# A change to a kernel

A Trainium2 kernel in raw Bass. Each change is traced through the code before it is run; then its result is given, and at the end why.

## The inputs

From the reference program:

~~~python
kernel_name = 'mk_gnn_preln_d4_gnn_r8_49b0ad'
~~~

The reference program's inputs, by name, type and shape:

~~~text
x: float32 [6250, 128]
src: int32 [206250]
dst: int32 [206250]
edge_attr_3: float32 [206250, 3]
edge_weight: float32 [206250]
L0_gnn_W: float32 [128, 128]
L0_gnn_attn_l: float32 [4, 32]
L0_gnn_attn_r: float32 [4, 32]
L0_gnn_bias: float32 [128]
L0_gnn_Wo: float32 [128, 128]
L0_gnn_bo: float32 [128]
L0_gnn_gamma: float32 [128]
L0_gnn_beta: float32 [128]
L1_gnn_weight: float32 [128, 128]
L1_gnn_lin1_w: float32 [128, 128]
L1_gnn_lin1_b: float32 [128]
L1_gnn_lin2_w: float32 [128, 128]
L1_gnn_lin2_b: float32 [128]
L2_gnn_W_up0: float32 [32, 32]
L2_gnn_W_up1: float32 [32, 32]
L2_gnn_mlp_w0: float32 [8, 64]
L2_gnn_mlp_b0: float32 [64]
L2_gnn_mlp_w1: float32 [64, 64]
L2_gnn_mlp_b1: float32 [64]
L2_gnn_mlp_w2: float32 [64, 128]
L2_gnn_mlp_b2: float32 [128]
L2_gnn_W_out0: float32 [64, 32]
L2_gnn_W_out1: float32 [64, 32]
L3_gnn_W: float32 [128, 128]
L3_gnn_bias: float32 [128]
L3_gnn_ln_gamma: float32 [128]
L3_gnn_ln_beta: float32 [128]
~~~

## The kernel

This version passes the check below. Parts that the changes do not touch are left out, as marked.

~~~python
import concourse.bass as bass
from concourse import mybir
from contextlib import ExitStack
import numpy as np
F32, BF16, I32 = mybir.dt.float32, mybir.dt.bfloat16, mybir.dt.int32
ALU = mybir.AluOpType
ACT = mybir.ActivationFunctionType
AX = mybir.AxisListType.X
P = 128
N = 6250
E = 206250
C = 128
H, F = 4, 32
NB = 8
HID = 64
TN = (N + P - 1) // P
NPAD = (TN + 1) * P
TG = 7
U = 4
B0 = 32
PIECE = 8
T = 51 * B0
GROUPS = T // U
# ... lines 24 to 30 stand in the diff
EPS = 1e-5
CI, CJ, CT, CP, CR, CN, C1, CO, CZ, CEND = 0, 128, 256, 384, 385, 386, 387, 388, 516, 645
MARKS = 6 * P
TP = 102
HEADW = B0 + 1
ROWM = 4 * H * HEADW + 4 * B0
# ... lines 37 to 50 left out
        self.eng, self.sem, self.done, self.step, self.per = eng, sem, 0, None, 0
# ... lines 52 to 84 left out
        step(n, n // slots, n % slots)
def uses(total, slots, r):
    return (total - r + slots - 1) // slots
def build(nc, a, out):
# ... lines 89 to 95 stand in the diff
    table3 = dram("table3", [NPAD, C])
    sums1 = [dram(f"sums1_{i}", [NPAD, W1]) for i in range(COPIES)]
    src_f = dram("src_f", [T, P])
    rel_f = dram("rel_f", [T, P])
    edge_marks = dram("edge_marks", [T, MARKS])
    tile_marks = dram("tile_marks", [BATCHES, ROWM])
    basis = dram("basis", [GROUPS * 2 * NB, 2 * P])
    used_sems = []
    with ctx:
        def clear_semaphores():
            with nc.Block() as block:
                @block.gpsimd
                def _(pool):
                    for each in used_sems:
                        pool.sem_clear(each)
            used_sems.clear()
        def alloc(stack):
            def sb(name, shape, dt=F32):
                return stack.enter_context(nc.sbuf_tensor(name, shape, dt))
            def ps(name, shape, dt=F32):
                return stack.enter_context(nc.psum_tensor(name, shape, dt))
            def one_sem(name):
                used_sems.append(stack.enter_context(nc.semaphore(name)))
                return used_sems[-1]
            def sem(name, n=None):
                return one_sem(name) if n is None else [one_sem(f"{name}{i}") for i in range(n)]
            return sb, ps, sem
        sb, _, _ = alloc(ctx)
# ... lines 124 to 129 stand in the diff
        X = sb("X", [P, TN, C])
        HN = sb("HN", [P, NPAD])
        ACC = sb("ACC", [P, 2, NPAD])
        SRC = sb("SRC", [P, T])
        REL = sb("REL", [P, T])
        DINV = sb("DINV", [P, TN])
        RSTD = sb("RSTD", [P, TN])
        D0 = sb("D0", [1, T], I32)
        ident = K[:, CI:CJ]
# ... lines 139 to 146 left out
        def windows(eng, tile):
            _, firsts = nc.values_load_multi_w_load_instructions(
                D0[0:1, bass.ds(tile, U)], engines=(eng.engine,), min_val=0, max_val=N,
                skip_runtime_bounds_check_because="a dst is a node number, and padding edges end at N")
# ... lines 151 to 261 stand in the diff
            with ExitStack() as st:
                sb, ps, sem = alloc(st)
                hnR = None if hn is not None else sb(f"hnR{L}", [P, 2, TG, C])
                turnedR = None if turned is not None else sb(f"turnedR{L}", [P, 2, TG * C])
                junk = sb(f"junk{L}", [P, TG, C])
                mean = sb(f"mean{L}", [P, TN])
                tiny = sb(f"tiny{L}", [P, 1])
                psT = ps(f"psT{L}", [P, 1 if project else 2, 8, C])
                psM = ps(f"psM{L}", [P, 8, C])
                s_chain, s_tiny, s_hn, s_sq, s_std, s_t, s_turned, s_prod, s_done, s_ones, s_out = (sem(f"{n}_j{L}") for n in (
                    "s_chain", "s_tiny", "s_hn", "s_sq", "s_std", "s_t", "s_turned", "s_prod", "s_done", "s_ones", "s_out"))
                def tiles(g):
                    return slice(g * TG, (g + 1) * TG)
                def centred(g):
# ... lines 276 to 279 left out
                with nc.Block() as block:
                    @block.sync
                    def _(sp):
                        load(sp)
                        if width > C:
                            sp.wait_ge(s_ones, 1)
                        for g in range(steps):
                            sp.wait_ge(s_done, g + 1)
                            sp.dma_start(table[g * TG * P:(g + 1) * TG * P, :].rearrange("(t p) c -> p t c", p=P), TAB[:, tiles(g), :]).then_inc(s_out, 16)
                        sp.dma_start(table[TN * P:NPAD, :], TAB[:, 0, :]).then_inc(s_out, 16)
                        sp.wait_ge(s_out, 16 * (steps + 1))
                    if pool is not None:
                        @block.gpsimd
                        def _(gpsimd):
                            pool(gpsimd)
# ... lines 295 to 343 left out
                    def _(pe):
                        def turn(g):
                            pe.wait_ge(s_hn, g + 1)
                            behind = g - (0 if project else 1)
                            if behind > 0:
                                pe.wait_ge(s_turned, behind)
                            for i in range(TG):
                                done = nc.tensor.transpose(psT[:, 0 if project else g % 2, i, :], centred(g)[:, i, :], ident)
                            done.then_inc(s_t, 1)
# ... lines 353 to 368 left out
                                products(g)
                        else:
                            turn(0)
                            for g in range(steps):
# ... lines 373 to 490 stand in the diff
            R = 3
            last = BATCHES - 1
            tail_tiles = EDGE_GROUPS * U - last * B0
            pieces = B0 // PIECE
# ... lines 495 to 500 left out
            target = sb("target0", [P, H, B0])
            hotT = sb("hotT0", [P, 2, PIECE, P], BF16)
            hots = [HN[:, 0:B0 * P].rearrange("p (t e) -> p t e", t=B0), spare[:, 0:B0 * P].rearrange("p (t e) -> p t e", t=B0)]
            marks = spare[:, B0 * P:B0 * P + R * MARKS].rearrange("p (r m) -> p r m", r=R)
            relB = [HN[:, (B0 + q * PIECE) * P:(B0 + (q + 1) * PIECE) * P] for q in range(2)] + [sb(f"relB0{q}", [P, PIECE * P])[:, :] for q in range(2, pieces)]
            rowm = sb("rowm0", [1, R, ROWM])
# ... lines 507 to 520 left out
            share = sb("share0", [1, H])
            spread = sb("spread0", [1, H, F])
            psE = ps("psE0", [P, 512])
            psS = ps("psS0", [R0, 512])
# ... lines 525 to 533 stand in the diff
            s_index = sem("s_index_e0", RI)
            s_erw, s_marks, s_rowm = (sem(n, R) for n in ("s_erw_e0", "s_marks_e0", "s_rowm_e0"))
            s_rel = sem("s_rel_e0", pieces)
            wide = H * HEADW
            def flatten(ap):
                return ap.rearrange("o h t -> o (h t)")
            with nc.Block() as block:
                @block.sync
                def _(sp):
                    def indices(n):
                        if n >= RI:
                            sp.wait_ge(s_rows[n % R], 16 * B0 * ((n - RI) // R + 1))
                        sp.dma_start(index[:, n % RI, :], a["src_batches"][n:n + 1, :, :].rearrange("b p t -> (b p) t")).then_inc(s_index[n % RI], 16)
                    def limbs(n):
                        r = n % R
                        if n >= R:
                            sp.wait_ge(s_turned, pieces * (n - R + 1))
                        for k in range(B0):
                            if k % U == 0:
                                firsts = windows(sp, n * B0 + k)
# ... lines 554 to 565 stand in the diff
                        if n + 2 < BATCHES:
                            indices(n + 2)
                        limbs(n)
                        flags(n)
                        if n % 8 == 7 and n // 8 < COPIES:
                            sp.dma_start(sums1[n // 8].rearrange("(t p) c -> p t c", p=P), K[:, CZ:CEND].unsqueeze(1).to_broadcast([P, NPAD // P, W1])).then_inc(s_clear, 16)
                    for r in range(RI):
                        sp.wait_ge(s_index[r], 16 * uses(BATCHES, RI, r))
                    for r in range(R):
                        sp.wait_ge(s_marks[r], 16 * H * uses(BATCHES, R, r))
                        sp.wait_ge(s_rowm[r], 16 * uses(BATCHES, R, r))
                        sp.wait_ge(s_erw[r], 16 * B0 * uses(BATCHES, R, r))
                @block.gpsimd
                def _(pool):
# ... lines 580 to 593 left out
                def _(act):
                    def fetch(n, q):
                        act.dma_start(relB[q], rel_f[n * B0 + q * PIECE:n * B0 + (q + 1) * PIECE, :].rearrange("t e -> (t e)").unsqueeze(0).to_broadcast([P, PIECE * P])).then_inc(s_rel[q], 16)
                    def one_hotsT(n, q):
                        act.wait_ge(s_rel[q], 16 * n + 16)
                        if n * pieces + q > 1:
                            act.wait_ge(s_turned, n * pieces + (q - 1))
                        nc.scalar.activation(relB[q], relB[q], ACT.Abs, bias=K[:, CN:CN + 1]).then_inc(s_abs, 1)
                        act.wait_ge(s_abs, n * pieces + (q + 1))
                        nc.scalar.activation(hotT[:, q % 2, :, :].rearrange("p t e -> p (t e)"), relB[q], ACT.Relu, bias=K[:, C1:C1 + 1], scale=-1.0).then_inc(s_hotT, 1)
                    def two(n, first):
                        if n < BATCHES:
                            for q in (first, first + 1):
                                one_hotsT(n, q)
                            if n + 1 < BATCHES:
# ... lines 609 to 616 stand in the diff
                    two(0, 2)
                    two(1, 0)
                    for n in range(BATCHES):
                        act.wait_ge(s_peak, n + 1)
                        nc.scalar.activation(decay[:, :], decay[:, :], ACT.Exp).then_inc(s_decay, 1)
                        act.wait_ge(s_shift, n + 1)
                        nc.scalar.activation(weight[:, :], weight[:, :], ACT.Exp).then_inc(s_exp, 1)
                        two(n + 1, 2)
                        two(n + 2, 0)
                    for q in range(pieces):
                        act.wait_ge(s_rel[q], 16 * BATCHES)
# ... lines 628 to 641 stand in the diff
                        cuts, keep, inF, inL, onF, onL = (marks[:, r, i * P:(i + 1) * P] for i in range(6))
                        cuts1 = marks[:, r, 1:P + 1]
                        cutF, keepF, cutB, keepB = (rowm[:, r, i * wide:(i + 1) * wide] for i in range(4))
                        linkF, joinF, linkB, joinB = (rowm[:, r, 4 * wide + i * B0:4 * wide + (i + 1) * B0].unsqueeze(1).to_broadcast([1, H, B0])
                                                      for i in range(4))
                        part = B0 // 4
                        for q in range(4):
                            done = one_hots(hots[s][:, q * part:(q + 1) * part, :], 4 * n + q)
                            if q == 3:
                                done.then_inc(s_hot, 1)
# ... lines 652 to 725 left out
                    for n in range(BATCHES):
                        chunk(n, lambda j: add(n - 1, j))
                    for j in range(J):
# ... lines 729 to 735 stand in the diff
                        r = n % R
                        if q == 0:
                            pe.wait_ge(s_erw[r], 16 * B0 * (n // R) + 16 * B0)
                        pe.wait_ge(s_hotT, n * pieces + (q + 1))
                        for k in range(q * PIECE, (q + 1) * PIECE):
                            done = nc.tensor.matmul(psE[:, k * 3 * H:(k + 1) * 3 * H], hotT[:, q % 2, k % PIECE, :], er[:, r, k, :], start=True, stop=True)
                        done.then_inc(s_turned, 1)
# ... lines 743 to 1262 left out
                        def _(sp):
                            sp.dma_start(index[:, :], a["src_cols"]).then_inc(s_index, 16)
                            def load(n, g, r):
                                sp.wait_ge(s_mid, n + 1)
                                sp.dma_start(base[:, r, :], basis[bass.ds(n * 2 * NB, 2 * NB), :]).then_inc(s_base[r], 16)
                            ring(sp, EDGE_GROUPS, R, load)
                            for r in range(R):
                                sp.wait_ge(s_base[r], 16 * uses(EDGE_GROUPS, R, r))
# ... lines 1271 to 1284 left out
                        def _(act):
                            def silus(n, g, r):
                                act.wait_ge(s_h0, n + 1)
                                nc.scalar.activation(h1[:, :], psA[:, 0, :], ACT.Silu, bias=b01[:, 0:1]).then_inc(s_h1, 1)
                                act.wait_ge(s_h1p, n + 1)
                                nc.scalar.activation(h2[:, r % 2, :], psA[:, 1, :], ACT.Silu, bias=b01[:, 1:2]).then_inc(s_h2, 1)
                            straight(EDGE_GROUPS, R, silus)
# ... lines 1292 to 1435 left out
                    def _(sp):
                        sp.dma_start(index[:, :], a["src_cols"]).then_inc(s_index, 16)
                        for i, name in enumerate(("bias", "ln_gamma", "ln_beta")):
                            sp.dma_start(rowsB[:, i, :], a["L3_gnn_" + name].unsqueeze(0).to_broadcast([P, C])).then_inc(s_rowsB, 16)
                        sp.wait_ge(s_index, 16)
# ... lines 1441 to 1495 left out
                    def _(pe):
                        def sums(n, g, r):
                            pe.wait_ge(s_hot, n + 1)
                            pe.wait_ge(s_rows[r], 16 * U * g + 16 * U)
                            for u in range(U):
                                pe.wait_ge(s_free, n * U + (u + 1))
                                nc.tensor.matmul(psS[:, u, 0:P], rows[:, r, u, :], hot[:, r % 2, u, :], start=True, stop=True).then_inc(s_sum, 1)
                        straight(EDGE_GROUPS, R, sums)
# ... lines 1504 to 1514 left out
                def tiles(g):
                    return slice(g * TG, (g + 1) * TG)
                with nc.Block() as block:
                    @block.sync
                    def _(sp):
                        for g in range(steps):
                            sp.wait_ge(s_sum, g + 1)
                            end = min((g + 1) * TG, TN - 1)
                            sp.dma_start(out[g * TG * P:end * P, :].rearrange("(t p) c -> p t c", p=P), X[:, g * TG:end, :]).then_inc(s_out, 16)
                        sp.dma_start(out[(TN - 1) * P:N, :], X[0:N - (TN - 1) * P, TN - 1, :]).then_inc(s_out, 16)
                        sp.wait_ge(s_out, 16 * (steps + 1))
                    @block.tensor
                    def _(pe):
                        for g in range(steps):
                            if g > 1:
                                pe.wait_ge(s_agg, g - 1)
                            for i in range(TG):
                                at = (g * TG + i) * P
                                done = nc.tensor.transpose(psT[:, g % 2, i, :], ACC[:, 0, at:at + P], ident)
                            done.then_inc(s_turn, 1)
# ... lines 1535 to 1615 left out
~~~

## The check

Each version is built for the chip and then run in the instruction-level simulator with its race detector on. The run must end, and the outputs must be finite and agree with the reference within bounds. A version can fail by a data race, a semaphore race, a deadlock, NaN or inf, wrong values, a read of memory that it has not written, or a refusal by the build. The simulator fills memory that was never written with NaN and refuses most reads of bytes that still belong to an earlier tile.

## Change 1, to the kernel above

~~~diff
--- before.py
+++ after.py
@@ -24,7 +24,7 @@
 EDGE_GROUPS = -(-E // (P * U))
 LOOP = -(-E // (P * U * 2))
 BATCHES = -(-E // (P * B0))
-W0 = 2 * H + C
+W0 = H + C
 W1 = C + 1
 COPIES = U
 BIG = 1e30
@@ -89,7 +89,7 @@
     ctx = ExitStack()
     def dram(name, shape, dt=F32):
         return nc.dram_tensor(name, shape, dt, kind="Internal").ap()
-    table0 = dram("table0", [NPAD, W0])
+    table0 = dram("table0", [TN * P, W0])
     limbs0 = dram("limbs0", [NPAD, 3 * H], BF16)
     table1 = dram("table1", [NPAD, W1])
     table2 = dram("table2", [NPAD, C])
@@ -124,6 +124,7 @@
         def pool_sems(name, n):
             return [ctx.enter_context(nc.semaphore(f"{name}{i}")) for i in range(n)]
         s_marked, s_clear = pool_sems("s_marked", 1)[0], pool_sems("s_clear", 1)[0]
+        s_ranked = pool_sems("s_ranked", 1)[0]
         gathered0, scattered1 = pool_sems("gathered0_", 3), pool_sems("scattered1_", U)
         gathered2, gathered3 = pool_sems("gathered2_", 4), pool_sems("gathered3_", 4)
         K = sb("K", [P, CEND])
@@ -151,111 +152,6 @@
             return firsts
         def flat(ap):
             return ap.rearrange("t e -> (t e)").rearrange("(p k) -> p k", p=P)
-        def node_stage(L, width, table, load, n_load, prepare, ones=0, extra=None, scale=None, clear=False, limbs=None):
-            with ExitStack() as st:
-                sb, ps, sem = alloc(st)
-                hn = HN[:, 0:TN * C].rearrange("p (t c) -> p t c", t=TN)
-                TAB = sb(f"TAB{L}", [P, TN, width + ones])
-                sq = TAB[:, :, 0:C]
-                WT = sb(f"WT{L}", [P, width])
-                WX = sb(f"WX{L}", [P, 2 * C])
-                mean = sb(f"mean{L}", [P, TN])
-                var = sb(f"var{L}", [P, TN])
-                turn = sb(f"turn{L}", [P, TG, C])
-                turned = sb(f"turned{L}", [P, TG, C])
-                psT = ps(f"psT{L}", [P, 8, C])
-                psM = ps(f"psM{L}", [P, 8, 2 * C])
-                s_w, s_chain, s_var, s_sqrt, s_rows, s_t, s_ht, s_prod, s_tab, s_done, s_ones, s_out = (sem(f"{n}_{L}") for n in (
-                    "s_w", "s_chain", "s_var", "s_sqrt", "s_rows", "s_t", "s_ht", "s_prod", "s_tab", "s_done", "s_ones", "s_out"))
-                s_clear, s_limbs = sem(f"s_clear_{L}"), sem(f"s_limbs_{L}")
-                if limbs is not None:
-                    LIMB = sb(f"LIMB{L}", [P, TN, 3, H], BF16)
-                    rest = sb(f"rest{L}", [P, TN, H])
-                steps = TN // TG
-                with nc.Block() as block:
-                    @block.sync
-                    def _(sp):
-                        if clear:
-                            sp.wait_ge(s_clear, 1)
-                        load(sp, WT, WX, s_w)
-                        sp.wait_ge(s_w, 16 * n_load)
-                        sp.wait_ge(s_done, steps)
-                        if ones:
-                            sp.wait_ge(s_ones, 1)
-                        sp.dma_start(table[0:TN * P, :].rearrange("(t p) c -> p t c", p=P), TAB[:, :, :]).then_inc(s_out, 16)
-                        sp.dma_start(table[TN * P:NPAD, :], TAB[:, 0, :]).then_inc(s_out, 16)
-                        if limbs is not None:
-                            sp.wait_ge(s_limbs, 1)
-                            sp.dma_start(limbs[0:TN * P, :].rearrange("(t p) c -> p t c", p=P), LIMB[:, :, :, :].rearrange("p t l h -> p t (l h)")).then_inc(s_out, 16)
-                            sp.dma_start(limbs[TN * P:NPAD, :], LIMB[:, 0, :, :].rearrange("p l h -> p (l h)")).then_inc(s_out, 16)
-                        sp.wait_ge(s_out, 32 if limbs is None else 64)
-                    @block.vector
-                    def _(dve):
-                        link = Chain(dve, s_chain)
-                        if clear:
-                            nc.vector.memset(WX[:, :], 0.0).then_inc(s_clear, 1)
-                        dve.wait_ge(s_w, 16 * n_load)
-                        prepare(link, WT, WX)
-                        link(nc.vector.reduce_sum(mean[:, :], X[:, :, :], axis=AX))
-                        link(nc.vector.tensor_scalar(mean[:, :], mean[:, :], 1.0 / C, None, ALU.mult))
-                        link(nc.vector.tensor_tensor(hn, X[:, :, :], mean[:, :].unsqueeze(2).to_broadcast([P, TN, C]), ALU.subtract))
-                        link(nc.vector.tensor_tensor(sq, hn, hn, ALU.mult))
-                        link(nc.vector.reduce_sum(var[:, :], sq, axis=AX))
-                        nc.vector.tensor_scalar(var[:, :], var[:, :], 1.0 / C, EPS, ALU.mult, ALU.add).then_inc(s_var, 1)
-                        dve.wait_ge(s_sqrt, 1)
-                        link(nc.vector.reciprocal(var[:, :], var[:, :]))
-                        link(nc.vector.tensor_tensor(hn, hn, var[:, :].unsqueeze(2).to_broadcast([P, TN, C]), ALU.mult))
-                        if ones:
-                            nc.vector.memset(TAB[:, :, width:width + ones], 1.0).then_inc(s_ones, 1)
-                        nc.vector.tensor_scalar(turn[:, :, :], hn[:, 0:TG, :], 0.0, None, ALU.max).then_inc(s_rows, 1)
-                        def store(at):
-                            if extra is not None:
-                                nc.vector.tensor_copy(extra[:, at, 0:C], psM[:, 0:TG, C:2 * C])
-                                nc.vector.tensor_copy(extra[:, at, C:2 * C], psT[:, 0:TG, :])
-                            if scale is None:
-                                nc.vector.tensor_copy(TAB[:, at, 0:width], psM[:, 0:TG, 0:width]).then_inc(s_done, 1)
-                            else:
-                                nc.vector.tensor_tensor(TAB[:, at, 0:width], psM[:, 0:TG, 0:width],
-                                                        scale[:, at].unsqueeze(2).to_broadcast([P, TG, width]), ALU.mult).then_inc(s_done, 1)
-                        with dve.Fori(0, steps - 1) as g:
-                            dve.wait_ge(s_t, g + 1)
-                            nc.vector.tensor_scalar(turn[:, :, :], hn[:, bass.ds((g + 1) * TG, TG), :], 0.0, None, ALU.max).then_inc(s_rows, 1)
-                            dve.wait_ge(s_prod, g + 1)
-                            store(bass.ds(g * TG, TG))
-                        dve.wait_ge(s_prod, steps)
-                        store(slice((steps - 1) * TG, TN))
-                        if limbs is not None:
-                            dve.wait_ge(s_done, steps)
-                            value = TAB[:, :, width - H:width]
-                            link(nc.vector.tensor_copy(LIMB[:, :, 0, :], value))
-                            link(nc.vector.tensor_tensor(rest[:, :, :], value, LIMB[:, :, 0, :], ALU.subtract))
-                            link(nc.vector.tensor_copy(LIMB[:, :, 1, :], rest[:, :, :]))
-                            link(nc.vector.tensor_tensor(rest[:, :, :], rest[:, :, :], LIMB[:, :, 1, :], ALU.subtract))
-                            nc.vector.tensor_copy(LIMB[:, :, 2, :], rest[:, :, :]).then_inc(s_limbs, 1)
-                    @block.scalar
-                    def _(act):
-                        act.wait_ge(s_var, 1)
-                        nc.scalar.activation(var[:, :], var[:, :], ACT.Sqrt).then_inc(s_sqrt, 1)
-                        with act.Fori(0, steps) as g:
-                            act.wait_ge(s_t, g + 1)
-                            nc.scalar.copy(turned[:, :, :], psT[:, 0:TG, :]).then_inc(s_ht, 1)
-                    @block.tensor
-                    def _(pe):
-                        with pe.Fori(0, steps) as g:
-                            pe.wait_ge(s_rows, g + 1)
-                            for i in range(TG):
-                                last = nc.tensor.transpose(psT[:, i, :], turn[:, i, :], ident)
-                            last.then_inc(s_t, 1)
-                            pe.wait_ge(s_ht, g + 1)
-                            for i in range(TG):
-                                if extra is None:
-                                    last = nc.tensor.matmul(psM[:, i, 0:width], turned[:, i, :], WT[:, :], start=True, stop=True)
-                                else:
-                                    nc.tensor.matmul(psM[:, i, 0:C], turned[:, i, :], WT[:, :], start=True, stop=True)
-                                    nc.tensor.matmul(psM[:, i, C:2 * C], turned[:, i, :], WX[:, 0:C], start=True, stop=True)
-                                    last = nc.tensor.matmul(psT[:, i, :], turned[:, i, :], WX[:, C:2 * C], start=True, stop=True)
-                            last.then_inc(s_prod, 1)
-                            pe.wait_ge(s_done, g + 1)
         def join(L, table, TAB, WT, load, prepare, update, project=None, first=None, pool=None, act_first=None, hn=None, turned=None, scale=None):
             steps, half = TN // TG, 4
             width = TAB.shape[2]
@@ -373,118 +269,213 @@
                                 if g + 1 < steps:
                                     turn(g + 1)
                                 products(g)
-        def load0(sp, WT, WX, s_w):
-            sp.dma_start(WT[:, 0:C], a["L0_gnn_W"]).then_inc(s_w, 16)
-            for i, name in enumerate(("L0_gnn_attn_l", "L0_gnn_attn_r")):
-                row = a[name].rearrange("h f -> (h f)").unsqueeze(0)
-                sp.dma_start(WX[:, i * C:(i + 1) * C], row.to_broadcast([P, C])).then_inc(s_w, 16)
-        def prepare0(link, WT, WX):
-            for i in range(2):
-                part = WX[:, i * C:(i + 1) * C]
-                link(nc.vector.tensor_tensor(part, WT[:, 0:C], part, ALU.mult))
-                link(nc.vector.reduce_sum(WT[:, C + i * H:C + (i + 1) * H], part.rearrange("p (h f) -> p h f", h=H), axis=AX))
-        staged = ExitStack()
-        with staged:
-            sb, ps, sem = alloc(staged)
+        with ExitStack() as st:
+            sb, ps, sem = alloc(st)
             TT = T // TP
+            steps = TN // TG
+            W = W0 + H
+            SLOTS = 3
             src_i = sb("src_i", [P, T], I32)
             src_v = sb("src_v", [P, T])
             rel = sb("rel", [TP, TT, P])
             rowm = sb("rowm", [BATCHES, ROWM])
+            dcol_i = sb("dcol_i", [P, T], I32)
+            scol_i = sb("scol_i", [P, T], I32)
+            first_i = sb("first_i", [P, T], I32)
+            edge_i = sb("edge_i", [TP, TT, P], I32)
+            ends_i = sb("ends_i", [BATCHES, 4, B0], I32)
+            ends = sb("ends", [BATCHES, 4, B0])
+            joins = sb("joins", [BATCHES, 4, B0])
+            first_v = HN[:, 0:T]
+            edge = HN[0:TP, T:T + TT * P].rearrange("p (t e) -> p t e", t=TT)
             marks = ACC[0:TP, :, :].rearrange("p b n -> p (b n)")[:, 0:TT * MARKS].rearrange("p (t k e) -> p t k e", t=TT, k=6)
-            with ExitStack() as st:
-                sb, ps, sem = alloc(st)
-                dcol_i = sb("dcol_i", [P, T], I32)
-                scol_i = sb("scol_i", [P, T], I32)
-                first_i = sb("first_i", [P, T], I32)
-                first_v = HN[:, 0:T]
-                edge_i = sb("edge_i", [TP, TT, P], I32)
-                edge = sb("edge", [TP, TT, P])
-                ends_i = sb("ends_i", [BATCHES, 4, B0], I32)
-                ends = sb("ends", [BATCHES, 4, B0])
-                joins = sb("joins", [BATCHES, 4, B0])
-                s_const, s_in, s_x, s_pad, s_float, s_chain, s_none, s_edge, s_ends, s_rel, s_rowm, s_marks = (sem(n + "_m") for n in (
-                    "s_const", "s_in", "s_x", "s_pad", "s_float", "s_chain", "s_none", "s_edge", "s_ends", "s_rel", "s_rowm", "s_marks"))
-                half = TN // 2
-                with nc.Block() as block:
-                    @block.sync
-                    def _(sp):
-                        sp.dma_start(edge_i[:, :, :], a["dst_rows"].rearrange("(p t) e -> p t e", p=TP)).then_inc(s_edge, 16)
-                        sp.dma_start(X[:, 0:half, :], a["x"][0:half * P, :].rearrange("(t p) c -> p t c", p=P)).then_inc(s_x, 16)
-                        first, last = a["dst_first"], a["dst_last"]
-                        full = (BATCHES - 1) * B0
-                        sp.dma_start(ends_i[:, 0, :], first.rearrange("o (c t) -> (o c) t", t=B0)).then_inc(s_ends, 16)
-                        sp.dma_start(ends_i[:, 1, :], last.rearrange("o (c t) -> (o c) t", t=B0)).then_inc(s_ends, 16)
-                        sp.wait_ge(s_none, 1)
-                        sp.dma_start(ends_i[1:BATCHES, 2, :], last[:, B0 - 1:B0 - 1 + full].rearrange("o (c t) -> (o c) t", t=B0)).then_inc(s_ends, 16)
-                        sp.dma_start(ends_i[0:1, 2, 1:B0], last[:, 0:B0 - 1]).then_inc(s_ends, 16)
-                        sp.dma_start(ends_i[0:BATCHES - 1, 3, :], first[:, 1:1 + full].rearrange("o (c t) -> (o c) t", t=B0)).then_inc(s_ends, 16)
-                        sp.dma_start(ends_i[BATCHES - 1:BATCHES, 3, 0:B0 - 1], first[:, full + 1:T]).then_inc(s_ends, 16)
-                        sp.dma_start(dcol_i[:, :], a["dst_cols"]).then_inc(s_in, 16)
-                        sp.dma_start(first_i[:, :], a["dst_first"].to_broadcast([P, T])).then_inc(s_in, 16)
-                        sp.dma_start(scol_i[:, :], a["src_cols"]).then_inc(s_in, 16)
-                        sp.dma_start(src_i[:, :], flat(a["src_rows"])).then_inc(s_in, 16)
-                        sp.dma_start(D0[:, :], a["dst_first"]).then_inc(s_in, 16)
-                        sp.wait_ge(s_rel, 1)
-                        sp.dma_start(rel_f.rearrange("(p t) e -> p t e", p=TP), rel[:, :, :]).then_inc(s_marked, 16)
-                        sp.wait_ge(s_rowm, 1)
-                        sp.dma_start(tile_marks, rowm[:, :]).then_inc(s_marked, 16)
-                        sp.wait_ge(s_marks, 1)
-                        sp.dma_start(edge_marks.rearrange("(p t) m -> p t m", p=TP), marks.rearrange("p t k e -> p t (k e)")).then_inc(s_marked, 16)
-                        sp.wait_ge(s_float, 1)
-                        sp.dma_start(flat(src_f), src_v[:, :]).then_inc(s_marked, 16)
-                        sp.wait_ge(s_x, 48)
-                        sp.wait_ge(s_const, 16)
-                    @block.scalar
-                    def _(act):
-                        act.dma_start(X[:, half:TN - 1, :], a["x"][half * P:(TN - 1) * P, :].rearrange("(t p) c -> p t c", p=P)).then_inc(s_x, 16)
-                        act.dma_start(K[:, :], a["consts"]).then_inc(s_const, 16)
-                        act.wait_ge(s_pad, 1)
-                        act.dma_start(X[0:N - (TN - 1) * P, TN - 1, :], a["x"][(TN - 1) * P:N, :]).then_inc(s_x, 16)
-                    @block.vector
-                    def _(dve):
-                        link = Chain(dve, s_chain)
-                        def lowered(out_, in_):
-                            return nc.vector.tensor_scalar(out_, in_, -1.0, BIG, ALU.add, ALU.mult)
-                        nc.vector.memset(ends_i[:, 2:4, :], -1).then_inc(s_none, 1)
-                        nc.vector.memset(X[:, TN - 1, :], 0.0).then_inc(s_pad, 1)
-                        link(nc.vector.memset(rowm[:, :], 0.0))
-                        dve.wait_ge(s_edge, 16)
-                        link(nc.vector.tensor_copy(edge[:, :, :], edge_i[:, :, :]))
-                        first = edge[:, :, 0:1].to_broadcast([TP, TT, P])
-                        final = edge[:, :, P - 1:P].to_broadcast([TP, TT, P])
-                        nc.vector.tensor_tensor(rel[:, :, :], edge[:, :, :], first, ALU.subtract).then_inc(s_rel, 1)
-                        nc.vector.memset(marks[:, :, 1, 0:1], 0.0)
-                        nc.vector.tensor_tensor(marks[:, :, 1, 1:P], edge[:, :, 1:P], edge[:, :, 0:P - 1], ALU.is_equal)
-                        nc.vector.tensor_tensor(marks[:, :, 4, :], edge[:, :, :], first, ALU.is_equal)
-                        link(nc.vector.tensor_tensor(marks[:, :, 5, :], edge[:, :, :], final, ALU.is_equal))
-                        lowered(marks[:, :, 0, :], marks[:, :, 1, :])
-                        lowered(marks[:, :, 2:4, :], marks[:, :, 4:6, :]).then_inc(s_marks, 1)
-                        dve.wait_ge(s_ends, 16 * 6)
-                        link(nc.vector.tensor_copy(ends[:, :, :], ends_i[:, :, :]))
-                        pairs = ((1, 2), (0, 2), (0, 3), (1, 3))
-                        for i, (one, two) in enumerate(pairs):
-                            done = nc.vector.tensor_tensor(joins[:, i, :], ends[:, one, :], ends[:, two, :], ALU.is_equal)
-                        link(done)
-                        wide = H * HEADW
-                        for i, at in ((0, 1), (2, 0)):
-                            keep = rowm[:, (i + 1) * wide:(i + 2) * wide].rearrange("c (h t) -> c h t", h=H)
-                            done = nc.vector.tensor_copy(keep[:, :, at:at + B0], joins[:, i, :].unsqueeze(1).to_broadcast([BATCHES, H, B0]))
-                        link(done)
-                        for i in (0, 2):
-                            lowered(rowm[:, i * wide:(i + 1) * wide], rowm[:, (i + 1) * wide:(i + 2) * wide])
-                        for i, j in ((0, 1), (2, 3)):
-                            at = 4 * wide + i * B0
-                            lowered(rowm[:, at:at + B0], joins[:, j, :])
-                            done = nc.vector.tensor_copy(rowm[:, at + B0:at + 2 * B0], joins[:, j, :])
-                        done.then_inc(s_rowm, 1)
-                        dve.wait_ge(s_in, 16 * 5)
-                        nc.vector.tensor_copy(src_v[:, :], src_i[:, :]).then_inc(s_float, 1)
-                        nc.vector.tensor_copy(SRC[:, :], scol_i[:, :])
-                        nc.vector.tensor_copy(REL[:, :], dcol_i[:, :])
-                        link(nc.vector.tensor_copy(first_v, first_i[:, :]))
-                        link(nc.vector.tensor_tensor(REL[:, :], REL[:, :], first_v, ALU.subtract))
-            node_stage(0, W0, table0, load0, 3, prepare0, limbs=limbs0)
+            space = ACC[:, :, :].rearrange("p b n -> p (b n)")
+            centred = space[:, 0:2 * TG * C].rearrange("p (r t c) -> p r t c", r=2, t=TG)
+            turned = space[:, 2 * TG * C:4 * TG * C].rearrange("p (r t c) -> p r t c", r=2, t=TG)
+            junk = space[:, 4 * TG * C:5 * TG * C].rearrange("p (t c) -> p t c", t=TG)
+            TAB = space[:, 5 * TG * C:5 * TG * C + SLOTS * TG * W0].rearrange("p (r t c) -> p r t c", r=SLOTS, t=TG)
+            WT = sb("WT0", [P, W])
+            WX = sb("WX0", [P, 2 * C])
+            mean = sb("mean0", [P, TN])
+            tiny = sb("tiny0", [P, 1])
+            target = sb("target_s", [P, TN, H])
+            rest = sb("rest0", [P, TN, H])
+            LIMB = sb("LIMB0", [P, TN, 3, H], BF16)
+            psT = ps("psT0", [P, 2, 8, C])
+            psM = ps("psM0", [P, 8, 2 * C])
+            (s_const, s_w, s_pad, s_tiny, s_none, s_hn, s_sq, s_std, s_t, s_turned, s_prod, s_done, s_limbs, s_out) = (sem(n + "_s") for n in (
+                "s_const", "s_w", "s_pad", "s_tiny", "s_none", "s_hn", "s_sq", "s_std", "s_t", "s_turned", "s_prod", "s_done", "s_limbs", "s_out"))
+            s_in, s_float, s_chain, s_edge, s_ends, s_rel, s_rowm, s_marks, s_small = (sem(n + "_m") for n in (
+                "s_in", "s_float", "s_chain", "s_edge", "s_ends", "s_rel", "s_rowm", "s_marks", "s_small"))
+            s_x = sem("s_x_s", steps)
+            s_tab = sem("s_tab_s", SLOTS)
+            def tiles(g):
+                return slice(g * TG, (g + 1) * TG)
+            with nc.Block() as block:
+                @block.sync
+                def _(sp):
+                    for g in range(steps):
+                        end = min((g + 1) * TG, TN - 1)
+                        sp.dma_start(X[:, g * TG:end, :], a["x"][g * TG * P:end * P, :].rearrange("(t p) c -> p t c", p=P)).then_inc(s_x[g], 16)
+                    sp.wait_ge(s_pad, 1)
+                    sp.dma_start(X[0:N - (TN - 1) * P, TN - 1, :], a["x"][(TN - 1) * P:N, :]).then_inc(s_x[steps - 1], 16)
+                    sp.dma_start(dcol_i[:, :], a["dst_cols"]).then_inc(s_in, 16)
+                    sp.dma_start(first_i[:, :], a["dst_first"].to_broadcast([P, T])).then_inc(s_in, 16)
+                    sp.dma_start(scol_i[:, :], a["src_cols"]).then_inc(s_in, 16)
+                    sp.dma_start(D0[:, :], a["dst_first"]).then_inc(s_in, 16)
+                    for g in range(steps):
+                        sp.wait_ge(s_done, g + 1)
+                        sp.dma_start(table0[g * TG * P:(g + 1) * TG * P, :].rearrange("(t p) c -> p t c", p=P), TAB[:, g % SLOTS, :, :]).then_inc(s_tab[g % SLOTS], 16)
+                    sp.wait_ge(s_limbs, 1)
+                    sp.dma_start(limbs0[0:TN * P, :].rearrange("(t p) c -> p t c", p=P), LIMB[:, :, :, :].rearrange("p t l h -> p t (l h)")).then_inc(s_out, 16)
+                    sp.dma_start(limbs0[TN * P:NPAD, :], LIMB[:, 0, :, :].rearrange("p l h -> p (l h)")).then_inc(s_out, 16)
+                    sp.wait_ge(s_float, 1)
+                    sp.dma_start(flat(src_f), src_v[:, :]).then_inc(s_small, 16)
+                    sp.wait_ge(s_rel, 1)
+                    sp.dma_start(rel_f.rearrange("(p t) e -> p t e", p=TP), rel[:, :, :]).then_inc(s_ranked, 16)
+                    sp.wait_ge(s_rowm, 1)
+                    sp.dma_start(tile_marks, rowm[:, :]).then_inc(s_small, 16)
+                    sp.wait_ge(s_marks, 1)
+                    sp.dma_start(edge_marks.rearrange("(p t) m -> p t m", p=TP), marks.rearrange("p t k e -> p t (k e)")).then_inc(s_marked, 16)
+                    for r in range(SLOTS):
+                        sp.wait_ge(s_tab[r], 16 * uses(steps, SLOTS, r))
+                    sp.wait_ge(s_out, 32)
+                    sp.wait_ge(s_small, 32)
+                    sp.wait_ge(s_ranked, 16)
+                @block.scalar
+                def _(act):
+                    act.dma_start(WT[:, 0:C], a["L0_gnn_W"]).then_inc(s_w, 16)
+                    for i, name in enumerate(("L0_gnn_attn_l", "L0_gnn_attn_r")):
+                        row = a[name].rearrange("h f -> (h f)").unsqueeze(0)
+                        act.dma_start(WX[:, i * C:(i + 1) * C], row.to_broadcast([P, C])).then_inc(s_w, 16)
+                    act.dma_start(K[:, :], a["consts"]).then_inc(s_const, 16)
+                    act.dma_start(edge_i[:, :, :], a["dst_rows"].rearrange("(p t) e -> p t e", p=TP)).then_inc(s_edge, 16)
+                    act.dma_start(src_i[:, :], flat(a["src_rows"])).then_inc(s_in, 16)
+                    first, final = a["dst_first"], a["dst_last"]
+                    full = (BATCHES - 1) * B0
+                    act.dma_start(ends_i[:, 0, :], first.rearrange("o (c t) -> (o c) t", t=B0)).then_inc(s_ends, 16)
+                    act.dma_start(ends_i[:, 1, :], final.rearrange("o (c t) -> (o c) t", t=B0)).then_inc(s_ends, 16)
+                    act.wait_ge(s_none, 1)
+                    act.dma_start(ends_i[1:BATCHES, 2, :], final[:, B0 - 1:B0 - 1 + full].rearrange("o (c t) -> (o c) t", t=B0)).then_inc(s_ends, 16)
+                    act.dma_start(ends_i[0:1, 2, 1:B0], final[:, 0:B0 - 1]).then_inc(s_ends, 16)
+                    act.dma_start(ends_i[0:BATCHES - 1, 3, :], first[:, 1:1 + full].rearrange("o (c t) -> (o c) t", t=B0)).then_inc(s_ends, 16)
+                    act.dma_start(ends_i[BATCHES - 1:BATCHES, 3, 0:B0 - 1], first[:, full + 1:T]).then_inc(s_ends, 16)
+                    act.wait_ge(s_tiny, 1)
+                    for g in range(steps):
+                        act.wait_ge(s_hn, g + 1)
+                        if g:
+                            act.wait_ge(s_std, g)
+                        for i in range(TG):
+                            at = g * TG + i
+                            done = nc.scalar.activation(junk[:, i, :], centred[:, g % 2, i, :], ACT.Square, accum_out=RSTD[:, at:at + 1])
+                        done.then_inc(s_sq, 1)
+                        act.wait_ge(s_t, g + 1)
+                        if g > 1:
+                            act.wait_ge(s_prod, g - 1)
+                        nc.scalar.activation(turned[:, g % 2, :, :], psT[:, g % 2, 0:TG, :], ACT.Relu).then_inc(s_turned, 1)
+                        act.wait_ge(s_sq, g + 1)
+                        nc.scalar.activation(RSTD[:, tiles(g)], RSTD[:, tiles(g)], ACT.Sqrt, bias=tiny[:, 0:1], scale=1.0 / C).then_inc(s_std, 1)
+                @block.vector
+                def _(dve):
+                    link = Chain(dve, s_chain)
+                    def lowered(out_, in_):
+                        return nc.vector.tensor_scalar(out_, in_, -1.0, BIG, ALU.add, ALU.mult)
+                    nc.vector.memset(X[:, TN - 1, :], 0.0).then_inc(s_pad, 1)
+                    nc.vector.memset(ends_i[:, 2:4, :], -1).then_inc(s_none, 1)
+                    nc.vector.memset(tiny[:, :], EPS).then_inc(s_tiny, 1)
+                    link(nc.vector.memset(rowm[:, :], 0.0))
+                    def centre(g):
+                        dve.wait_ge(s_x[g], 32 if g == steps - 1 else 16)
+                        link(nc.vector.reduce_sum(mean[:, tiles(g)], X[:, tiles(g), :], axis=AX))
+                        link(nc.vector.tensor_scalar(mean[:, tiles(g)], mean[:, tiles(g)], 1.0 / C, None, ALU.mult))
+                        if g > 1:
+                            dve.wait_ge(s_t, g - 1)
+                            dve.wait_ge(s_sq, g - 1)
+                        nc.vector.tensor_tensor(centred[:, g % 2, :, :], X[:, tiles(g), :], mean[:, tiles(g)].unsqueeze(2).to_broadcast([P, TG, C]), ALU.subtract).then_inc(s_hn, 1)
+                    def store(g):
+                        dve.wait_ge(s_std, g + 1)
+                        link(nc.vector.reciprocal(RSTD[:, tiles(g)], RSTD[:, tiles(g)]))
+                        dve.wait_ge(s_prod, g + 1)
+                        if g >= SLOTS:
+                            dve.wait_ge(s_tab[g % SLOTS], 16 * (g // SLOTS))
+                        by = RSTD[:, tiles(g)].unsqueeze(2)
+                        nc.vector.tensor_tensor(target[:, tiles(g), :], psM[:, 0:TG, W0:W], by.to_broadcast([P, TG, H]), ALU.mult)
+                        nc.vector.tensor_tensor(TAB[:, g % SLOTS, :, :], psM[:, 0:TG, 0:W0], by.to_broadcast([P, TG, W0]), ALU.mult).then_inc(s_done, 1)
+                    centre(0)
+                    dve.wait_ge(s_w, 48)
+                    for i in range(2):
+                        part = WX[:, i * C:(i + 1) * C]
+                        link(nc.vector.tensor_tensor(part, WT[:, 0:C], part, ALU.mult))
+                        done = nc.vector.reduce_sum(WT[:, C + i * H:C + (i + 1) * H], part.rearrange("p (h f) -> p h f", h=H), axis=AX)
+                    done.then_inc(s_w, 1)
+                    for g in range(1, steps):
+                        centre(g)
+                        store(g - 1)
+                    store(steps - 1)
+                    dve.wait_ge(s_done, steps)
+                    link(nc.vector.tensor_copy(LIMB[:, :, 0, :], target[:, :, :]))
+                    link(nc.vector.tensor_tensor(rest[:, :, :], target[:, :, :], LIMB[:, :, 0, :], ALU.subtract))
+                    link(nc.vector.tensor_copy(LIMB[:, :, 1, :], rest[:, :, :]))
+                    link(nc.vector.tensor_tensor(rest[:, :, :], rest[:, :, :], LIMB[:, :, 1, :], ALU.subtract))
+                    nc.vector.tensor_copy(LIMB[:, :, 2, :], rest[:, :, :]).then_inc(s_limbs, 1)
+                    dve.wait_ge(s_in, 16 * 5)
+                    nc.vector.tensor_copy(src_v[:, :], src_i[:, :]).then_inc(s_float, 1)
+                    dve.wait_ge(s_edge, 16)
+                    link(nc.vector.tensor_copy(edge, edge_i[:, :, :]))
+                    first = edge[:, :, 0:1].to_broadcast([TP, TT, P])
+                    final = edge[:, :, P - 1:P].to_broadcast([TP, TT, P])
+                    nc.vector.tensor_tensor(rel[:, :, :], edge, first, ALU.subtract).then_inc(s_rel, 1)
+                    dve.wait_ge(s_ends, 16 * 6)
+                    link(nc.vector.tensor_copy(ends[:, :, :], ends_i[:, :, :]))
+                    pairs = ((1, 2), (0, 2), (0, 3), (1, 3))
+                    for i, (one, two) in enumerate(pairs):
+                        done = nc.vector.tensor_tensor(joins[:, i, :], ends[:, one, :], ends[:, two, :], ALU.is_equal)
+                    link(done)
+                    wide = H * HEADW
+                    for i, at in ((0, 1), (2, 0)):
+                        keep = rowm[:, (i + 1) * wide:(i + 2) * wide].rearrange("c (h t) -> c h t", h=H)
+                        done = nc.vector.tensor_copy(keep[:, :, at:at + B0], joins[:, i, :].unsqueeze(1).to_broadcast([BATCHES, H, B0]))
+                    link(done)
+                    for i in (0, 2):
+                        lowered(rowm[:, i * wide:(i + 1) * wide], rowm[:, (i + 1) * wide:(i + 2) * wide])
+                    for i, j in ((0, 1), (2, 3)):
+                        at = 4 * wide + i * B0
+                        lowered(rowm[:, at:at + B0], joins[:, j, :])
+                        done = nc.vector.tensor_copy(rowm[:, at + B0:at + 2 * B0], joins[:, j, :])
+                    done.then_inc(s_rowm, 1)
+                    nc.vector.tensor_copy(SRC[:, :], scol_i[:, :])
+                    nc.vector.tensor_copy(REL[:, :], dcol_i[:, :])
+                    link(nc.vector.tensor_copy(first_v, first_i[:, :]))
+                    link(nc.vector.tensor_tensor(REL[:, :], REL[:, :], first_v, ALU.subtract))
+                    for r in range(SLOTS):
+                        dve.wait_ge(s_tab[r], 16 * uses(steps, SLOTS, r))
+                    nc.vector.memset(marks[:, :, 1, 0:1], 0.0)
+                    nc.vector.tensor_tensor(marks[:, :, 1, 1:P], edge[:, :, 1:P], edge[:, :, 0:P - 1], ALU.is_equal)
+                    nc.vector.tensor_tensor(marks[:, :, 4, :], edge, first, ALU.is_equal)
+                    link(nc.vector.tensor_tensor(marks[:, :, 5, :], edge, final, ALU.is_equal))
+                    lowered(marks[:, :, 0, :], marks[:, :, 1, :])
+                    lowered(marks[:, :, 2:4, :], marks[:, :, 4:6, :]).then_inc(s_marks, 1)
+                @block.tensor
+                def _(pe):
+                    pe.wait_ge(s_const, 16)
+                    def turn(g):
+                        pe.wait_ge(s_hn, g + 1)
+                        if g > 1:
+                            pe.wait_ge(s_turned, g - 1)
+                        for i in range(TG):
+                            done = nc.tensor.transpose(psT[:, g % 2, i, :], centred[:, g % 2, i, :], ident)
+                        done.then_inc(s_t, 1)
+                    turn(0)
+                    pe.wait_ge(s_w, 49)
+                    for g in range(steps):
+                        if g + 1 < steps:
+                            turn(g + 1)
+                        pe.wait_ge(s_turned, g + 1)
+                        if g:
+                            pe.wait_ge(s_done, g)
+                        for i in range(TG):
+                            done = nc.tensor.matmul(psM[:, i, 0:W], turned[:, g % 2, i, :], WT[:, :], start=True, stop=True)
+                        done.then_inc(s_prod, 1)
         with ExitStack() as st:
             sb, ps, sem = alloc(st)
             R0 = H * B0
@@ -525,9 +516,9 @@
             psB = ps("psB0", [P, 512])
             psP = ps("psAlpha0", [P, 512])
             psA = ps("psA0", [P, 4, 512])
-            (s_ready, s_hot, s_abs, s_hotT, s_turned, s_score, s_scoreR, s_low, s_tail, s_carry, s_carryC, s_peak, s_decay,
+            (s_hot, s_abs, s_hotT, s_turned, s_score, s_scoreR, s_low, s_tail, s_carry, s_carryC, s_peak, s_decay,
              s_shift, s_exp, s_lowS, s_tailS, s_share, s_cols, s_alpha, s_alphaT, s_msg, s_sum, s_free, s_chain) = (sem(n + "_e0") for n in (
-                 "s_ready", "s_hot", "s_abs", "s_hotT", "s_turned", "s_score", "s_scoreR", "s_low", "s_tail", "s_carry",
+                 "s_hot", "s_abs", "s_hotT", "s_turned", "s_score", "s_scoreR", "s_low", "s_tail", "s_carry",
                  "s_carryC", "s_peak", "s_decay", "s_shift", "s_exp", "s_lowS", "s_tailS", "s_share", "s_cols", "s_alpha",
                  "s_alphaT", "s_msg", "s_sum", "s_free", "s_chain"))
             s_rows = gathered0
@@ -554,12 +545,13 @@
                             sp.dma_start(er[:, r, k, :], limbs0[bass.ds(firsts[k % U], P), :]).then_inc(s_erw[r], 16)
                     def flags(n):
                         r = n % R
+                        if n == 0:
+                            sp.wait_ge(s_marked, 16)
                         if n >= R:
                             sp.wait_ge(s_msg, 4 * (n - R + 1))
                         for h in range(H):
                             sp.dma_start(marks[h * B0:(h + 1) * B0, r, :], edge_marks[n * B0:(n + 1) * B0, :]).then_inc(s_marks[r], 16)
                         sp.dma_start(rowm[:, r, :], tile_marks[n:n + 1, :]).then_inc(s_rowm[r], 16)
-                    sp.wait_ge(s_marked, 64)
                     for n in range(2):
                         indices(n)
                     for n in range(BATCHES):
@@ -609,8 +601,6 @@
                                 act.wait_ge(s_hotT, n * pieces + (first + 2))
                                 for q in (first, first + 1):
                                     fetch(n + 1, q)
-                    act.wait_ge(s_marked, 64)
-                    act.wait_ge(s_ready, 1)
                     for q in range(pieces):
                         fetch(0, q)
                     two(0, 0)
@@ -628,14 +618,13 @@
                 @block.vector
                 def _(dve):
                     link = Chain(dve, s_chain)
-                    dve.wait_ge(s_marked, 64)
+                    dve.wait_ge(s_marked, 16)
                     nc.vector.memset(ACC[:, 0, :], 0.0)
                     nc.vector.memset(tailM[:, :, :], -BIG)
                     nc.vector.memset(headM[:, :, :], -BIG)
                     nc.vector.memset(runS[:, :, :], 0.0)
                     nc.vector.memset(tailS[:, :, :], 0.0)
                     link(nc.vector.memset(headS[:, :, :], 0.0))
-                    dve.sem_inc(s_ready, 1)
                     def chunk(n, between):
                         g, r, s = n // R, n % R, n % 2
                         tiles = tail_tiles if n == last else B0
@@ -729,7 +718,6 @@
                         add(last, j)
                 @block.tensor
                 def _(pe):
-                    pe.wait_ge(s_ready, 1)
                     def turned(n, q):
                         if n >= BATCHES:
                             return
~~~

### Trace

1. Hunks in order.
 - `W0` goes from 136 to 132; `table0` from 6400 rows to `TN * P` = 49*128 = 6272.
 - Semaphore `s_ranked` is added, held by `ctx`.
 - `node_stage` is removed.
 - `load0`, `prepare0`, the marks block and the `node_stage` call become one block. It has tiles in `ACC` and `HN`, PSUM `psT0` and `psM0`, and new semaphores.
 - Edge stage: `s_ready` is dropped, `s_marked` 64 becomes 16 on sync and vector, and the scalar and tensor waits go.

2. Layout. `WT` has W = 136 columns: 128 features, 4 left scores, 4 right scores. Before, the table held all 136 and the limbs came from `width - H:width`, the right scores. Now `psM[:, 0:TG, 0:W0]` carries features and left scores, and `psM[:, 0:TG, W0:W]` goes to `target`, the source of the limbs. The meanings agree. The lines that gather `table0` are left out; a source at column C onward still finds the left scores. Node rows up to 6250 lie below 6272, and seven DMAs of 896 rows write all 6272. Windows read `limbs0`, which is still 6400 rows with both parts written.

3. Space. PSUM: `psT` is 2*8*128*4 = 8192 bytes and `psM` 8*256*4 = 8192, 16 KiB exactly. Each `psM` row is 1 KiB, so 136 floats never cross a bank. In `ACC` (12800 floats), `TAB` ends at 4480 + 3*7*132 = 7252, and `marks` at 16*768 = 12288. In `HN`, `edge` ends at 1632 + 2048 = 3680. SBUF is roughly 124 KB of lasting tiles plus 58 KB here, far from the limit on the printed tiles.

4. Inputs. `s_x[g]` gets 16 for g = 0..5; `s_x[6]` gets 16 for tiles 42..47 and 16 for tile 48, and `centre(6)` waits for 32. The tile 48 DMA follows `s_pad`, so the memset does not overwrite it, and padded rows are zero. `s_in` receives dcol, first, scol, D0 and src: 80, which is `16 * 5`. `s_ends` gets six increments, 96; the last four come after `s_none`. `K` is read by tensor after `s_const` 16; later blocks follow the block end.

5. `s_w`: can 49 be met without the weights? Three DMAs give 48. Vector waits for 48 before it changes WX, and its last `reduce_sum` adds 1. So 49 needs both, with no other mixture. The first `reduce_sum` has no increment, but vector is strict FIFO and a linked instruction follows it before the increment.

6. Ring on `centred`. `centre(2)` waits `s_t` 1 and `s_sq` 1, so both readers of slot 0 have finished group 0. `centre(6)` waits for 5 and 5, covering group 4. Tensor: `turn(2)` waits `s_turned` 1, so scalar has read `psT[:, 0]`; `turn(6)` waits 5, for group 4. During a turn scalar reads the other half, which is other banks. `turned`: scalar at g = 2 waits `s_prod` 1, at g = 6 waits 5, covering products(4).

7. `psM` is single. products(g) waits `s_done` g; `store(g-1)` increments only on its second read of `psM`, after the `target` read in FIFO order. `store` reads after `s_prod` g+1. Tensor and vector never meet in those banks.

8. RSTD and `junk`. Each group writes its own RSTD columns by `accum_out`; Sqrt follows `s_sq` g+1, reciprocal follows `s_std` g+1 and is linked before its use. `junk` for g waits `s_std` g, and that Sqrt itself waited on `s_sq` g. The arithmetic is sqrt(sum/128 + EPS); moving a positive reciprocal past Relu and the matmul keeps the value.

9. `TAB` slots. `store(3)` waits `s_tab[0]` 16, `store(6)` waits 32: exactly the two prior DMAs of slot 0. Slots 1 and 2 at g = 4 and 5 wait 16.

10. Does the order deadlock? Vector: centre(0), weights, centre(1), store(0). Tensor: turn(0), wait 49, turn(1), products(0). store(0) needs products(0), which needs turn(1) and hence centre(1), already issued. A middle trip g = 3: centre(3) needs `s_t` 2; store(2) needs products(2), which needs turn(3) and `s_done` 2 from store(1). Last: products(6) needs no turn and `s_done` 6. Scalar at g needs `s_prod` g-1, already on its way. Sync waits limbs, float, rel, rowm, marks, the order in which vector signals them. All closed.

11. Does `marks` overwrite live data in `ACC`? Vector waits the `s_tab` totals 48, 32, 32 = 7 DMAs. It has also seen `s_prod` 7 (all transposes and reads of `turned`, after `s_turned` 7) and `s_std` 7 (all squares). Every reader and writer has finished. `edge` is linked after its copy; `first_v` occupies HN 0..1631, disjoint from 1632 onward. `rowm` is wholly memset first and its later passes are linked.

12. Leaving the block. Sync waits the table, limbs, `s_small` 32 and `s_ranked` 16. Only the `edge_marks` DMA may be in flight, reading ACC partitions 0..101. Who touches ACC next? Vector waits `s_marked` 16 before `memset(ACC[:, 0, :])` and everything after it. Sync's `flags(0)` waits for 16 before its marks DMAs, and they also read `edge_marks`. The definition of `spare` is left out; its 4096 + 2304 = 6400 columns suggest an ACC half, whose printed writers are just these two. No released tile is a source of that DMA, so new tiles may take the old space.

13. Removed waits. Scalar's `fetch(0, q)` reads `rel_f`, finished through `s_ranked`, and writes HN columns 4096 onward or own tiles; `edge` was only used by vector in the closed block. Scalar then touches `decay` after `s_peak` and `weight` after `s_shift`, both behind vector's memsets. `limbs(0)` reads `limbs0`, done at `s_out` 32. Tensor's first matmul waits `s_erw` and `s_hotT` and writes `psE`, which the vector memsets do not touch. The printed lines keep no user of `s_ready` and no 64.

14. Forecast. The riskiest access is the edge stage's reuse of ACC while the `edge_marks` DMA is still reading it. It is closed by `dve.wait_ge(s_marked, 16)` and the same wait in `flags(0)`. The gather from the narrower table stands on left-out lines; no fault shows in the printed ones, so a pass is expected.

Verdict before the run: it passes the check (chance of passing: 83 in 100).

### Result

The version passed the check. It also gave the right result on a Trainium2 chip.

## Why change 1 passed

A near version failed with a semaphore race:

~~~text
SemaphoreRace: DVE (I-278) waits for semaphore $130 s_tab_s >= 16, which can be met by SP (I-66) (incremented it to 16) and also by SP (I-70) (incremented it to 48): on hardware the wait may pass after either.
~~~

From that version to this one (the hunks that bear on the fault; 3 others are left out):

~~~diff
--- before.py
+++ after.py
@@ -304,9 +304,10 @@
             psT = ps("psT0", [P, 2, 8, C])
             psM = ps("psM0", [P, 8, 2 * C])
-            (s_const, s_w, s_pad, s_tiny, s_none, s_hn, s_sq, s_std, s_t, s_turned, s_prod, s_done, s_tab, s_limbs, s_out) = (sem(n + "_s") for n in (
-                "s_const", "s_w", "s_pad", "s_tiny", "s_none", "s_hn", "s_sq", "s_std", "s_t", "s_turned", "s_prod", "s_done", "s_tab", "s_limbs", "s_out"))
+            (s_const, s_w, s_pad, s_tiny, s_none, s_hn, s_sq, s_std, s_t, s_turned, s_prod, s_done, s_limbs, s_out) = (sem(n + "_s") for n in (
+                "s_const", "s_w", "s_pad", "s_tiny", "s_none", "s_hn", "s_sq", "s_std", "s_t", "s_turned", "s_prod", "s_done", "s_limbs", "s_out"))
             s_in, s_float, s_chain, s_edge, s_ends, s_rel, s_rowm, s_marks, s_small = (sem(n + "_m") for n in (
                 "s_in", "s_float", "s_chain", "s_edge", "s_ends", "s_rel", "s_rowm", "s_marks", "s_small"))
             s_x = sem("s_x_s", steps)
+            s_tab = sem("s_tab_s", SLOTS)
             def tiles(g):
                 return slice(g * TG, (g + 1) * TG)
@@ -325,5 +326,5 @@
                     for g in range(steps):
                         sp.wait_ge(s_done, g + 1)
-                        sp.dma_start(table0[g * TG * P:(g + 1) * TG * P, :].rearrange("(t p) c -> p t c", p=P), TAB[:, g % SLOTS, :, :]).then_inc(s_tab, 16)
+                        sp.dma_start(table0[g * TG * P:(g + 1) * TG * P, :].rearrange("(t p) c -> p t c", p=P), TAB[:, g % SLOTS, :, :]).then_inc(s_tab[g % SLOTS], 16)
                     sp.wait_ge(s_limbs, 1)
                     sp.dma_start(limbs0[0:TN * P, :].rearrange("(t p) c -> p t c", p=P), LIMB[:, :, :, :].rearrange("p t l h -> p t (l h)")).then_inc(s_out, 16)
@@ -396,5 +398,5 @@
                         dve.wait_ge(s_prod, g + 1)
                         if g >= SLOTS:
-                            dve.wait_ge(s_tab, 16 * (g - SLOTS + 1))
+                            dve.wait_ge(s_tab[g % SLOTS], 16 * (g // SLOTS))
                         by = RSTD[:, tiles(g)].unsqueeze(2)
                         nc.vector.tensor_tensor(target[:, tiles(g), :], psM[:, 0:TG, W0:W], by.to_broadcast([P, TG, H]), ALU.mult)
~~~

The place that could most easily have broken is the reuse of the three `TAB` slots. `store(3)` overwrites slot 0, so the table DMA of group 0 must have finished reading it.

The near version counted all seven DMAs on one `s_tab` and waited `16 * (g - SLOTS + 1)`, which is 16 at g = 3. By then the DMAs of groups 0, 1 and 2 can all be in flight. The message says the wait for 16 "can be met by SP (I-66) (incremented it to 16) and also by SP (I-70) (incremented it to 48)". These are likely the DMAs of groups 0 and 2. The Trainium skill's DMA page gives the rule: a DMA's engines finish independently, so two DMAs in flight on one semaphore can fill the count before the first has landed.

Here each slot has its own semaphore, through `.then_inc(s_tab[g % SLOTS], 16)` and `dve.wait_ge(s_tab[g % SLOTS], 16 * (g // SLOTS))`. At g = 3 only group 0 has incremented `s_tab[0]`, because group 3's DMA waits for the `s_done` of `store(3)`. At g = 6 the wait is 32, for groups 0 and 3. Group 3's DMA is issued only after the wait for 16 has passed, and group 6's only after the wait for 32, so no later DMA can fill either count.

The trace in hindsight. The forecast was right. Step 9 decided the spot that the near version got wrong: slot 0 waits 16 at g = 3 and 32 at g = 6, and the prior DMAs of that slot are exactly one and two. It did not say why a shared semaphore would fail there. Step 11's totals 48, 32, 32 also recount.

Steps 2 and 12 rested on left-out lines: the gathers from the narrower `table0`, and the definition of `spare`. The simulator pass and the right result on the chip settle the gather's columns and rows. For the reuse of `ACC` under the `edge_marks` DMA, the race detector raised nothing, and the printed `s_marked` waits explain it.

To carry over. When a change turns a whole-table store into a ring of slots drained by DMAs, check that each slot's reuse wait counts that slot's DMAs, and that any DMA on the same semaphore that the wait does not count is issued only after the wait has passed or after the counted DMAs have finished. A running count over all slots on one semaphore does not name the DMA that finished when those DMAs can be in flight together.
